# A change to a kernel

A Trainium2 kernel in raw Bass. Each change is traced through the code before it is run; then its result is given, and at the end why.

## The inputs

From the reference program:

~~~python
kernel_name = 'mk_decoder_preln_d1_seqx_r2_84d666'
~~~

The reference program's inputs, by name, type and shape:

~~~text
x: float32 [16, 100, 512]
ctx_1024: float32 [16, 722, 512]
L0_attn_WQ: float32 [512, 2048]
L0_attn_bQ: float32 [2048]
L0_attn_WK: float32 [512, 512]
L0_attn_bK: float32 [512]
L0_attn_WV: float32 [512, 2048]
L0_attn_bV: float32 [2048]
L0_attn_WO: float32 [512, 512]
L0_attn_bO: float32 [512]
L0_attn_sink_scalars: float32 [64]
L0_attn_v_nulls: float32 [64, 32]
L0_xattn_Wq: float32 [512, 512]
L0_xattn_bq: float32 [512]
L0_xattn_Wk: float32 [512, 512]
L0_xattn_bk: float32 [512]
L0_xattn_Wv: float32 [512, 512]
L0_xattn_bv: float32 [512]
L0_xattn_Wo: float32 [512, 512]
L0_xattn_bo: float32 [512]
L0_ffn_w_freq_real: float32 [512, 512]
L0_ffn_w_freq_imag: float32 [512, 512]
L0_ffn_bias: float32 [512]
~~~

## The kernel

This version passes the check below. Parts that the changes do not touch are left out, as marked.

~~~python
from contextlib import ExitStack
import numpy as np
import concourse.bass as bass
import concourse.mybir as mybir
F32 = mybir.dt.float32
F32R = mybir.dt.float32r
ALU = mybir.AluOpType
ACT = mybir.ActivationFunctionType
AX = mybir.AxisListType
B, T, D, KV = 16, 100, 512, 722
DH, NH, NBR = 32, 16, 4
CC = D // 128
BRANCHES = [(16, 0), (128, 16), (128, 0), (256, 144)]
LIVE = [br for br, (high, low) in enumerate(BRANCHES) if low < T]
NL = len(LIVE)
assert LIVE == list(range(NL)) and NL == NBR - 1
# ... lines 17 to 19 left out
RMS_EPS = float(np.finfo(np.float32).eps)
# ... lines 21 to 26 left out
    def count(self, per, k):
        n = self.const * per + k
        return n if self.reg is None else self.reg * (self.factor * per) + n
def need(eng, sem, value):
    if not isinstance(value, int) or value > 0:
        eng.wait_ge(sem, value)
def settle(eng):
    eng.nop(nofuse=True)
class Order:
    def __init__(self, eng, sem):
        self.eng, self.sem, self.n = eng, sem, 0
    def mark(self, ins):
        ins.then_inc(self.sem, 1)
        self.n += 1
        return self.n
# ... lines 42 to 52 left out
def row_stats(dve, order, x, stats, mv, done):
    order.after(order.mark(dve.bn_stats(stats, x)))
    order.after(order.mark(dve.bn_aggr(mv, stats)))
    dve.tensor_scalar(mv[:, 1:2], mv[:, 1:2], LN_EPS, None, ALU.add).then_inc(done, 1)
FOLDS = ("pp", "mp", "pm", "mm")
EVEN, BETWEEN, ODD = slice(0, D // 2 + 1), slice(1, D // 2), slice(D // 2 + 1, D)
class Early:
    def __init__(self, nc, A, ctx):
        self.signs_in, self.w_in = (ctx.enter_context(nc.semaphore(n)) for n in ("early_signs_in", "early_w_in"))
        self.fold_in = [ctx.enter_context(nc.semaphore(f"early_fold_in{c}")) for c in range(CC)]
        with ExitStack() as below:
            sb = lambda n, s: below.enter_context(nc.sbuf_tensor("early_" + n, s, F32))
# ... lines 65 to 68 left out
    def load(self, sp):
        A = self.A
        sp.dma_start(self.signs[:, :, :, :], A["fold_signs"]).then_inc(self.signs_in, 16)
        for c in range(CC):
            rows = slice(128 * c, 128 * c + 128)
# ... lines 74 to 79 left out
def self_program(nc, A, early, x1_dram, y3_dram):
    NQ = NL * D
# ... lines 82 to 85 left out
    HK = 4
    CAP = HK * NL
    RING = NH * NL * T // D
    SV = 2
    with ExitStack() as ctx:
        sb = lambda n, s, d=F32: ctx.enter_context(nc.sbuf_tensor("sa_" + n, s, d))
        ps = lambda n, s: ctx.enter_context(nc.psum_tensor("sa_" + n, s, F32))
        sem = lambda n: ctx.enter_context(nc.semaphore("sa_" + n))
        heads = lambda t, n: t.rearrange("p (h d) -> p h d", h=n)
        WqkH, WqkL = sb("WqkH", [128, CC, NQK], F32R), sb("WqkL", [128, CC, NQK], F32R)
        WvH, WvL = sb("WvH", [128, CC, SV * D], F32R), sb("WvL", [128, CC, SV * D], F32R)
        Wv, WO = sb("Wv", [128, CC, (NBR - SV) * D]), sb("WO", [128, CC, D])
        ident = sb("ident", [128, 128])
        cos, sin = sb("cos", [T, DH // 2]), sb("sin", [T, DH // 2])
        bias_qk, bias_o = sb("bias_qk", [T, NQK]), sb("bias_o", [T, D])
        bv3, vn3, es3, k3, r3, cb = (sb(n, [128, CC]) for n in ("bv3", "vn3", "es3", "k3", "r3", "cb"))
        bvl = sb("bvl", [128, NL, CC])
        xin, xn = sb("xin", [T, D]), sb("xn", [T, D])
        xres_all, x1_all = sb("xres", [T + 1, D]), sb("x1", [T + 1, D])
        xres, x1 = xres_all[0:T, :], x1_all[0:T, :]
        stats, mv, rstd = sb("stats", [T, 6]), sb("mv", [T, 2]), sb("rstd", [T, 1])
        xT = sb("xT", [128, CC, T])
        xTh, xTl = sb("xTh", [128, CC, T], F32R), sb("xTl", [128, CC, T], F32R)
        xsum, out3 = sb("xsum", [128, CC, B]), sb("out3", [128, CC, B])
        qk, rq, ss = sb("qk", [T, NQK]), sb("rq", [T, NQK]), sb("ss", [T, HEADS])
        minus_half, step = sb("minus_half", [T, HEADS]), sb("step", [1, 1])
        tmp = sb("tmp", [T, HEADS * DH // 2])
# ... lines 113 to 120 stand in the diff
        x_in, xres_in, x1_out = sem("x_in"), sem("xres_in"), sem("x1_out")
        setup_in = sem("setup_in")
        ident_in, bias_in, bulk_in = sem("ident_in"), sem("bias_in"), sem("bulk_in")
        dve_order, pool_order = sem("dve_order"), sem("pool_order")
        staged = [sem(f"staged{r}") for r in range(RING)]
        hi_made, lo_made = sem("hi_made"), sem("lo_made")
        sink_steps, null_weights, null_values = sem("sink_steps"), sem("null_weights"), sem("null_values")
        xn_ready, y3_ready, y3_mm, y3_out = (sem(n) for n in ("xn_ready", "y3_ready", "y3_mm", "y3_out"))
        var_ready, rstd_ready, ss_ready, norm_ready = (sem(n) for n in ("var_ready", "rstd_ready", "ss_ready", "norm_ready"))
        xT_mm, xT_hi, xT_copy, xT_lo, sum_ready = (sem(n) for n in ("xT_mm", "xT_hi", "xT_copy", "xT_lo", "sum_ready"))
        v3_mm, out3_ready = sem("v3_mm"), sem("out3_ready")
        qk_mm, qk_ready, sq_ready, roped = sem("qk_mm"), sem("qk_ready"), sem("sq_ready"), sem("roped")
# ... lines 133 to 141 stand in the diff
        QKU = len(UNITS)
        UNITS += [(A["WV"], piece(n), WvH, WvL, c, piece(n)) for n in range(SV) for c in range(CC)]
        stage = [E[:, :, :, :].rearrange("p h n q -> p (h n q)")[:, piece(u)] for u in range(RING)]
        null = slice(96, T + 1)
        NULLS = T + 1 - 96
        row = rb[null, :, :].rearrange("p n q -> p (n q)")
        null_bias = [xres_all[null, :], x1_all[null, :], row[:, 0:D]]
        sinks0, tanh0, exp0 = (row[:, D + 64 * n:D + 64 * n + NH * NL] for n in range(3))
        BIAS = [
            (bias_qk[:, 0:NQ], A["bQ"][0:1, 0:NQ].broadcast_to((T, NQ))),
            (bias_qk[:, NQ:NQK], A["bK"][0:1, :].broadcast_to((T, D))),
            (cos[:, :], A["cos"]), (sin[:, :], A["sin"]),
        ]
        SETUP = [
            (bv3[:, :], A["bV_cols"][:, NL * CC:]),
            (vn3[:, :], A["v_nulls_cols"][:, NL * CC:]),
            (es3[:, :], A["sinks_cols"][:, NL * CC:]),
            (sinks0, A["sinks"][0:1, 0:NL * NH].broadcast_to((NULLS, NL * NH))),
            (V[null, :, :].rearrange("p n d -> p (n d)"), A["v_nulls"][0:1, 0:NQ].broadcast_to((NULLS, NQ))),
        ]
        SETUP += [(t, A["bV"][0:1, D * n:D * n + D].broadcast_to((NULLS, D))) for n, t in enumerate(null_bias)]
        SETUP += [(bvl[:, n, :], A["bV_cols"][:, CC * n:CC * n + CC]) for n in range(NL)]
        BULK = [(Wv[:, c, :], A["WV"][128 * c:128 * c + 128, SV * D:]) for c in range(CC)]
# ... lines 165 to 176 stand in the diff
            body(At(0), cur=True, prev=False, nxt=True, far=True)
            body(At(1), cur=True, prev=True, nxt=True, far=True)
            for n in range(2, B - 2):
                body(At(n), cur=True, prev=True, nxt=True, far=True)
            body(At(B - 2), cur=True, prev=True, nxt=True, far=False)
            body(At(B - 1), cur=True, prev=True, nxt=False, far=False)
            body(At(B), cur=False, prev=True, nxt=False, far=False)
        def batch_of(dram, b, n):
            i = b.const + n if b.reg is None else b.reg + (b.const + n)
            return dram[bass.ds(i, 1)].rearrange("o t d -> (o t) d")
        @block.sync
        def _(sp):
            sp.dma_start(xin[:, :], A["x"][0]).then_inc(x_in, 16)
            sp.dma_start(ident[:, :], A["ident"]).then_inc(ident_in, 16)
            for u, (w, cols, _, _, c, _) in enumerate(UNITS):
                if u >= RING:
                    sp.wait_ge(hi_made, u - RING + 1)
                    sp.wait_ge(lo_made, u - RING + 1)
                sp.dma_start(stage[u % RING], w[128 * c:128 * c + 128, cols]).then_inc(staged[u % RING], 16)
            def body(b, cur, prev, nxt, far):
                if far:
                    need(sp, xn_ready, b.count(1, 2))
# ... lines 199 to 202 left out
                if prev:
                    if b.const == 1:
                        sp.wait_ge(null_values, NL)
                    need(sp, x1_ready, b.count(1, -1))
# ... lines 207 to 210 left out
                    sp.wait_ge(x1_ready, b.count(1, 0))
# ... lines 212 to 218 left out
        def _(pool):
            order = Order(pool, pool_order)
            order.mark(pool.memset(minus_half[:, :], -0.5))
# ... lines 222 to 225 left out
            def nulls():
                pool.wait_ge(setup_in, 16 * len(SETUP))
                pool.drain()
                for n in range(NL):
                    need(pool, null_values, n)
                    pool.tensor_tensor(V[null, n, :], V[null, n, :], null_bias[n], ALU.subtract).then_inc(null_values, 1)
                pool.wait_ge(null_values, NL)
            def body(b, cur, prev, nxt, far):
                bn = b.next()
                def mask(g):
                    pool.wait_ge(e_ready, b.count(NH, 4 * g + 4))
                    order.mark(pool.tensor_tensor(step[:, :], minus_half[0:1, 0:1], minus_half[0:1, 0:1], ALU.mult))
                    for br in LIVE:
                        high, low = BRANCHES[br]
                        part = E[0:T, 4 * g:4 * g + 4, br, :]
                        windows = [(-low, 1)] + ([(high - 1, -1)] if high < T else [])
                        for base, sign in windows:
# ... lines 243 to 248 left out
                            else:
                                order.mark(ins)
# ... lines 251 to 278 left out
        def _(act):
            def highs(units):
                for u in units:
                    _, _, high, _, c, to = UNITS[u]
                    act.wait_ge(staged[u % RING], 16 * (u // RING + 1))
                    act.activation(high[:, c, to], stage[u % RING], ACT.Copy).then_inc(hi_made, 1)
            def null_exps():
                act.wait_ge(setup_in, 16 * len(SETUP))
                act.activation(tanh0, sinks0, ACT.Tanh).then_inc(sink_steps, 1)
                act.activation(r3[:, :], es3[:, :], ACT.Tanh).then_inc(sink_steps, 1)
                act.wait_ge(sink_steps, 2)
                act.activation(exp0, tanh0, ACT.Exp).then_inc(sink_steps, 1)
                act.activation(es3[:, :], r3[:, :], ACT.Exp).then_inc(sink_steps, 1)
                act.wait_ge(sink_steps, 4)
                act.wait_ge(lo_made, len(UNITS))
                for br in range(NL):
                    w = exp0[:, NH * br:NH * br + NH].unsqueeze(2).broadcast_to((NULLS, NH, T))
                    act.activation(E[null, :, br, :], w, ACT.Copy).then_inc(null_weights, 1)
            def body(b, cur, prev, nxt, far):
                bn = b.next()
                def value(br):
# ... lines 300 to 316 stand in the diff
                    if cur and g == 1:
                        value(2)
                    if cur:
                        act.wait_ge(hT_mm, b.count(QC // 4, g + 1))
                        act.activation(qkTh[:, 4 * g:4 * g + 4, :], heads(pp[:, hT_bank(g), 0:4 * T], 4),
                                       ACT.Copy).then_inc(hT_hi, 1)
                    if nxt and g == 1:
                        act.wait_ge(xT_mm, bn.count(1, 1))
                        act.activation(xTh[:, :, :], heads(pt[:, 0:CC * T], CC), ACT.Copy).then_inc(xT_hi, 1)
                if nxt and not cur:
                    highs(range(2, 3 * CC))
                for g in range(QB + 1):
                    if nxt and not cur and 0 < g < QB:
                        highs(range((g + 1) * CC + CC, (g + 2) * CC + CC))
                    if cur and g < NH // 4:
                        for h in range(4 * g, 4 * g + 4):
                            act.wait_ge(s_mm, b.count(NH, h + 1))
                            act.activation(E[0:T, h, :, :], heads(pq[0:T, h % 4, 0:NL * T], NL), ACT.Exp).then_inc(e_ready, 1)
                    if nxt and g:
                        n = g - 1
                        if n == 0:
                            need(act, hT_mm, bn.count(QC // 4, 0))
                        act.wait_ge(qk_ready, bn.count(QB, g))
                        act.activation(rq[:, D * n:D * n + D], qk[:, D * n:D * n + D], ACT.Square).then_inc(sq_ready, 1)
                if nxt and not cur:
                    null_exps()
            each_batch(act, body)
        @block.vector
        def _(dve):
            order = Order(dve, dve_order)
            then = lambda ins: order.after(order.mark(ins))
            def lows(units):
                for u in units:
                    _, _, high, low, c, to = UNITS[u]
# ... lines 351 to 361 stand in the diff
                then(dve.tensor_tensor(cb[:, :], cb[:, :], bvl[:, 2, :], ALU.add))
                then(dve.tensor_scalar(cb[:, :], cb[:, :], 1.0 / NBR, None, ALU.mult))
                dve.wait_ge(sink_steps, 4)
                then(dve.tensor_tensor(k3[:, :], es3[:, :], vn3[:, :], ALU.mult))
                then(dve.scalar_tensor_tensor(k3[:, :], bv3[:, :], float(T), k3[:, :], ALU.mult, ALU.add))
                then(dve.tensor_scalar(r3[:, :], es3[:, :], float(T), float(NBR), ALU.add, ALU.mult))
                then(dve.reciprocal(r3[:, :], r3[:, :]))
            half = DH // 2
            seg = lambda t, n: heads(t[:, D * n:D * n + D], NH)
            cos3, sin3 = (t[:, :].unsqueeze(1).broadcast_to((T, NH, half)) for t in (cos, sin))
            ta, tb = (heads(tmp[:, NH * half * n:NH * half * (n + 1)], NH) for n in range(2))
            def body(b, cur, prev, nxt, far):
                bn = b.next()
                def rope(n):
                    q, r = seg(qk, n), seg(rq, n)
                    even, odd = q[:, :, 0:DH:2], q[:, :, 1:DH:2]
                    first, second = r[:, :, 0:half], r[:, :, half:DH]
                    dve.wait_ge(norm_ready, bn.count(QB, n + 1))
                    then(dve.tensor_tensor(q, q, ss[:, NH * n:NH * n + NH].unsqueeze(2).broadcast_to((T, NH, DH)), ALU.mult))
                    order.mark(dve.tensor_tensor(ta, odd, sin3, ALU.mult))
                    whole = order.mark(dve.tensor_tensor(first, even, cos3, ALU.mult))
                    order.mark(dve.tensor_tensor(tb, odd, cos3, ALU.mult))
                    turned = order.mark(dve.tensor_tensor(second, even, sin3, ALU.mult))
                    order.after(whole)
                    order.mark(dve.tensor_tensor(first, first, ta, ALU.subtract))
# ... lines 387 to 392 left out
                def normalised(n):
                    need(dve, xT_mm, n)
# ... lines 395 to 405 left out
                def squares(n):
# ... lines 407 to 409 left out
                    if n < NL:
                        then(ins)
                        ins = dve.tensor_scalar(part, part, 1.0 / DH, RMS_EPS, ALU.mult, ALU.add)
                    ins.then_inc(ss_ready, 1)
                def turned():
                    dve.wait_ge(xT_hi, bn.count(1, 1))
                    dve.tensor_copy(xT[:, :, :], heads(pt[:, 0:CC * T], CC)).then_inc(xT_copy, 1)
                    dve.wait_ge(xT_copy, bn.count(1, 1))
                    dve.tensor_tensor(xTl[:, :, :], xT[:, :, :], xTh[:, :, :].bitcast(F32), ALU.subtract).then_inc(xT_lo, 1)
                def summed():
                    at = bn.const if bn.reg is None else bn.reg + bn.const
                    dve.tensor_reduce(xsum[:, :, bass.ds(at, 1)], xT[:, :, :], AX.X, ALU.add).then_inc(sum_ready, 1)
                if nxt and not cur:
# ... lines 423 to 427 left out
                    lows(range(2, CC))
                    lows(range(CC, 2 * CC))
                    dve.wait_ge(bias_in, 16 * len(BIAS))
                    biased(0)
                    lows(range(2 * CC, 3 * CC))
                    squares(0)
                    biased(1)
                    lows(range(3 * CC, 4 * CC))
                    squares(1)
                    biased(2)
                    lows(range(QKU, QKU + 2))
                    squares(2)
                    biased(3)
                    lows(range(QKU + 2, QKU + CC))
                    squares(3)
                    rope(0)
                    lows(range(QKU + CC, len(UNITS)))
                    rope(1)
                    statistics(1)
                    summed()
# ... lines 448 to 462 stand in the diff
                if prev:
                    dve.wait_ge(num_used, b.count(NL, 2 - NL))
                    order.mark(dve.tensor_tensor(rb[:, 0, :], rb[:, 0, :], rb[:, 1, :], ALU.add))
                    dve.wait_ge(num_used, b.count(NL, 0))
                    order.after(order.n)
                    dve.tensor_tensor(rb[:, 0, :], rb[:, 0, :], rb[:, 2, :], ALU.add).then_inc(ctx_ready, 1)
                if cur:
                    low(2)
                    low(3)
                if nxt:
                    turned()
                if prev:
                    need(dve, x1_out, b.count(16, -16))
                    dve.wait_ge(xres_in, b.count(16, 0))
                    dve.wait_ge(y_mm, b.count(1, 0))
                    dve.tensor_tensor(x1[:, :], pw[0:T, :], xres[:, :], ALU.add).then_inc(x1_ready, 1)
                if not (cur or nxt or far):
                    dve.wait_ge(y3_mm, 1)
                    dve.tensor_tensor(xn[0:B, :], pp[0:B, 0, :], bias_o[0:B, :], ALU.add).then_inc(y3_ready, 1)
                if nxt:
                    summed()
                    biased(0)
                    biased(1)
                    squares(0)
                    biased(2)
                    squares(1)
                    biased(3)
                    squares(2)
                    squares(3)
                    rope(0)
                if far:
                    statistics(b.const + 2)
                if nxt:
                    rope(1)
                if cur and not nxt:
                    each = lambda t: t[:, :].unsqueeze(2).broadcast_to((128, CC, B))
                    dve.wait_ge(v3_mm, 1)
                    then(dve.tensor_tensor(out3[:, :, :], pw[:, 0:CC * B].rearrange("p (c b) -> p c b", c=CC),
# ... lines 501 to 509 stand in the diff
                if far:
                    normalised(b.const + 2)
                if cur and not prev:
                    constants()
                order.finish()
            each_batch(dve, body)
        @block.tensor
        def _(pe):
            pe.wait_ge(ident_in, 16)
            def value(br):
                for c in range(CC):
                    if br < SV:
                        last = split3(pe, pp[0:T, v_bank(br), :], xTh[:, c, :], xTl[:, c, :],
                                      WvH[:, c, piece(br)], WvL[:, c, piece(br)], c == 0, c == CC - 1)
                    else:
                        last = pe.matmul(pp[0:T, v_bank(br), :], xT[:, c, :], Wv[:, c, piece(br - SV)],
                                         start=c == 0, stop=c == CC - 1)
                last.then_inc(v_mm, 1)
            def body(b, cur, prev, nxt, far):
                bn = b.next()
                def turn(g):
                    pe.wait_ge(roped, b.count(QB, g + 1))
                    if g == 0:
                        pe.wait_ge(v_ready, b.count(NL, 2))
                    elif g == 2:
                        pe.wait_ge(v_ready, b.count(NL, 3))
                    else:
                        pe.wait_ge(hT_lo, b.count(QC // 4, (g + 1) // 2))
                    for i in range(4):
# ... lines 539 to 557 stand in the diff
                    if not prev:
                        pe.wait_ge(bulk_in, 16 * len(BULK))
                    value(2)
# ... lines 561 to 567 stand in the diff
                if cur:
# ... lines 569 to 575 stand in the diff
                    last.then_inc(y_mm, 1)
                if not (cur or nxt or far):
                    pe.wait_ge(out3_ready, 1)
                    pe.wait_ge(v_ready, NL * B)
                    for c in range(CC):
                        last = pe.matmul(pp[0:B, 0, :], out3[:, c, :], WO[:, c, :], start=c == 0, stop=c == CC - 1)
                    last.then_inc(y3_mm, 1)
                if cur:
                    pe.wait_ge(hT_lo, b.count(QC // 4, QC // 4))
                for n in range(QB):
                    if cur:
                        for h in range(4 * n, 4 * n + 4):
                            if h < 4:
                                need(pe, num_used, b.count(NL, 0))
                            else:
                                pe.wait_ge(e_ready, b.count(NH, h - 3))
                            rows, g = slice(DH * (h % 4), DH * (h % 4) + DH), h // 4
                            q = lambda t: t[rows, g:NL * 4:4, :]
                            k = lambda t: t[rows, NL * 4 + g, :]
                            split3(pe, heads(pq[0:T, h % 4, 0:NL * T], NL), k(qkTh), k(qkTl), q(qkTh), q(qkTl),
                                   True, True).then_inc(s_mm, 1)
                    if nxt:
# ... lines 598 to 603 left out
                        cols = slice(D * n, D * n + D)
                        for c in range(CC):
                            last = split3(pe, pp[0:T, qk_bank(n), :], xTh[:, c, :], xTl[:, c, :],
                                          WqkH[:, c, cols], WqkL[:, c, cols], c == 0, c == CC - 1)
                        last.then_inc(qk_mm, 1)
                if cur and not nxt:
                    pe.wait_ge(sum_ready, B)
                    pe.wait_ge(x1_ready, b.count(1, 0))
                    for o in range(CC):
                        for c in range(CC):
                            at = NQ - SV * D + 128 * o
                            last = pe.matmul(pw[:, B * o:B * o + B], Wv[:, c, at:at + 128], xsum[:, c, :],
                                             start=c == 0, stop=c == CC - 1)
                    last.then_inc(v3_mm, 1)
                if nxt:
                    for br in range(SV):
                        if not cur:
                            pe.wait_ge(lo_made, QKU + CC * br + CC)
                        pe.wait_ge(qk_ready, bn.count(QB, QB - 1 + br))
                        value(br)
                if cur:
                    pe.wait_ge(v_ready, b.count(NL, NL))
                    pe.wait_ge(masked, b.count(1, 1))
# ... lines 627 to 649 stand in the diff
    def __init__(self, i):
        self.i = i
        self.rest = i == 12
        self.g, self.t = divmod(i, 3)
        self.rows = 4 * self.REST if self.rest else 128
        self.dims = 128 if self.rest else 2 * DH
    def blocks(self):
        if self.rest:
            return [(DH * g, slice(self.REST * g, self.REST * (g + 1)), 3 * DH, g, slice(T - self.REST, T))
                    for g in range(4)]
        out = []
        for n in range(2):
            h = self.t + n
            lo, hi = max(128 * self.t, T * h), min(128 * self.t + 128, T * h + T)
            out.append((DH * n, slice(lo - 128 * self.t, hi - 128 * self.t), DH * h, self.g, slice(lo - T * h, hi - T * h)))
        return out
def cross_program(nc, A, early, x1_dram, y3_dram, out_dram):
    NT = 13
    STEPS = [[Tile(i) for i in range(NT)][2 * s:2 * s + 2] for s in range(7)]
    TILES = [t for s in STEPS for t in s]
# ... lines 670 to 675 left out
    SLICES = [(half, kind, n) for half in range(2) for kind, n in
              [("K", g) for g in range(4)] + [("V", 3 * half + k) for k in range(3)]]
# ... lines 678 to 683 left out
    with ExitStack() as ctx:
        sb = lambda n, s, d=F32: ctx.enter_context(nc.sbuf_tensor("ca_" + n, s, d))
        ps = lambda n, s: ctx.enter_context(nc.psum_tensor("ca_" + n, s, F32))
        sem = lambda n: ctx.enter_context(nc.semaphore("ca_" + n))
        chunks = lambda t, n: t.rearrange("p (c d) -> p c d", c=n)
        KH, K32, KL, V = [None, None], [None, None], [None, None], [None, None]
        def own(p):
            KH[p] = sb(f"KH{p}", [128, CC, KV], F32R)
            with ExitStack() as below:
                K32[p] = below.enter_context(nc.sbuf_tensor(f"ca_K32{p}", [128, CC, KV], F32))
            KL[p] = sb(f"KL{p}", [128, CC, KV], F32R)
            V[p] = sb(f"V{p}", [128, KC, D])
# ... lines 696 to 698 left out
        S = [sb(f"S{r}", [128, KV]) for r in range(SLOTS)]
# ... lines 700 to 702 left out
        folded, spread = early.fold["pp"], early.fold["mp"]
        WkH, WkL, WvH, WvL = (sb(n, [128, CC, D], F32R) for n in ("WkH", "WkL", "WvH", "WvL"))
        WqT, WoT = sb("WqT", [128, CC, D]), sb("WoT", [128, CC, D])
        ident = sb("ident", [128, 128])
# ... lines 707 to 715 left out
        REST = Tile.REST
# ... lines 717 to 731 left out
        NUM, DEN = 0, 2 * T
# ... lines 733 to 756 left out
        y_mm, x2_ready, x2f_ready, f_mm, out_ready = (
            sem(n) for n in ("y_mm", "x2_ready", "x2f_ready", "f_mm", "out_ready"))
        SETUP = [(ident[:, :], A["ident"]), (tail_keys[:, :], A["tail_keys"]),
# ... lines 760 to 762 left out
                 (bias_o[:, :], A["xbo"][0:1, :].broadcast_to((T, D))),
                 (bias_f[:, :], A["ffn_bias"][0:1, :].broadcast_to((T, D)))]
# ... lines 765 to 827 left out
        def _(sp):
            def load_context(b, half):
                k0, kn = HALVES[half]
                i = b.const + 1 if b.reg is None else b.reg * b.factor + (b.const + 1)
                for piece in range(2):
                    need(sp, ctx_hi, b.next().count(4, 2 * half + piece - 1))
                    need(sp, ctx_lo, b.next().count(4, 2 * half + piece - 1))
                    src = A["ctxT"][bass.ds(i, 1), 256 * piece:256 * piece + 256, k0:k0 + kn]
                    sp.dma_start(raw[:, piece, :, 0:kn], src.rearrange("o (c p) k -> p (o c) k", p=128)).then_inc(ctx_in[piece], 16)
            def rest_queries(b):
                sp.wait_ge(zeroed, 4)
                need(sp, s_mm, b.count(NT, 0))
# ... lines 840 to 852 left out
            def body(b, par, tiles, prev, nxt):
# ... lines 854 to 858 left out
                if nxt:
                    need(sp, x1T_mm, b.count(1, 1))
# ... lines 861 to 879 left out
        def _(pool):
            for i in range(B):
                pool.dma_start(x1_dram[i], y3_dram[i:i + 1, :].broadcast_to((T, D)),
# ... lines 883 to 886 left out
            order.mark(pool.memset(minus_half[:, :], -0.5))
            order.mark(pool.memset(minus_one[:, :], -1.0))
# ... lines 889 to 896 left out
            def context_low(bn, piece):
                kn, cs = HALVES[piece // 2][1], slice(2 * (piece % 2), 2 * (piece % 2) + 2)
# ... lines 899 to 903 left out
            def shifts(tb, tp, t):
                r, rows = ring(t, tp), slice(0, t.rows)
# ... lines 906 to 908 left out
            def weights(tb, tp, t):
                r, rows = ring(t, tp), slice(0, t.rows)
# ... lines 911 to 914 left out
            def inverse(tb, tp, t):
                r, k, rows = ring(t, tp), slot(tb, t), slice(0, t.rows)
                ob, oi = slot_before(tb, t)
                need(pool, o_mm, parts_done(ob, Tile(oi)))
# ... lines 919 to 922 left out
            def scales(done):
                order.after(order.mark(pool.tensor_scalar(rstd[:, :], squares[:, :], 1.0 / D, LN_EPS, ALU.mult, ALU.add)))
                order.after(order.mark(pool.tensor_tensor(rstd[:, :], rstd[:, :], minus_half[:, :], ALU.pow)))
                pool.tensor_tensor(center[:, :], away[:, :], rstd[:, :], ALU.mult).then_inc(done, 1)
            def place_output(tb, tp, t):
# ... lines 928 to 930 left out
                if n == 0:
                    need(pool, y_mm, tb.count(1, 0))
                pool.wait_ge(o_kept, tb.count(GROUPS, n + 1))
                pool.tensor_tensor(ctxT[:, n, :], NR[:, 0, :], NR[:, 1, :], ALU.mult).then_inc(ot_ready, 1)
            def query_low(bn):
                pool.drain()
                for h in range(4):
                    rows, cols = slice(DH * h, DH * h + DH), slice(T * h, T * h + T)
                    pool.wait_ge(q_hi, bn.count(4, h + 1))
                    need(pool, q_lo, bn.count(4, h))
# ... lines 941 to 989 left out
        def _(pe):
# ... lines 991 to 997 left out
            for c in range(CC):
                pe.wait_ge(spread_ready, c + 1)
                for k in range(CC):
                    last = pe.matmul(acc[:, k, :], early.dft[:, c, 128 * k:128 * k + 128], spread[:, c, :],
# ... lines 1002 to 1007 left out
            def project(bn, pn, n):
# ... lines 1009 to 1012 left out
                need(pe, kv_out, bn.count(NSL, n - 1))
                cH, cL = context_of(bn, half)
                for c in range(CC):
                    if kind == "K":
                        cols = slice(128 * k, 128 * k + 128)
                        last = split3(pe, pF[:, n % 2, 0:kn], WkH[:, c, cols], WkL[:, c, cols],
                                      cH[:, c, 0:kn], cL[:, c, 0:kn], c == 0, c == CC - 1)
                    else:
                        keys = slice(KEY0[k] - k0, KEY0[k] - k0 + 128)
# ... lines 1022 to 1024 left out
            def transposed(x, done):
                for c in range(CC):
                    last = pe.transpose(pX[:, T * c:T * c + T], x[:, 128 * c:128 * c + 128], ident[0:T, 0:T])
                last.then_inc(done, 1)
            def score(tb, tp, t):
# ... lines 1030 to 1036 left out
                need(pe, s_ready, tb.count(NT, t.i))
                parts = [(slice(0, 512 - SPLIT), slice(SPLIT, 512)), (slice(512 - SPLIT, KV), slice(512, KV + SPLIT))]
                for keys, cols in parts:
# ... lines 1040 to 1042 left out
                    else:
                        rows = slice(128 * t.t, 128 * t.t + 128)
# ... lines 1045 to 1047 left out
            def weights_T(tb, tp, t):
                pe.wait_ge(p_ready, tb.count(NT, t.i + 1))
                need(pe, pt_ready, tb.count(NT, t.i))
                for k in range(KC):
                    last = pe.transpose(pT[:, 128 * k:128 * k + t.rows],
                                        S[slot(tb, t)][0:t.rows, KEY0[k]:KEY0[k] + 128], ident[0:t.rows, 0:t.rows])
                last.then_inc(pt_mm, 1)
            def rest_values(tb, tp, t):
# ... lines 1056 to 1059 left out
                pe.matmul(pO[3 * DH:128, DEN:DEN + n], rZ[0:n, r:r + 1].broadcast_to((n, DH)), ident[0:n, 0:n],
                          start=True, stop=True)
                for g in range(4):
                    at = NUM + REST * g
                    for k in range(KC):
                        last = pe.matmul(pO[3 * DH:128, at:at + REST], V[tp][:, k, 128 * g + 3 * DH:128 * g + 128],
                                         PT[t.i % 2][:, k, REST * g:REST * g + REST], start=k == 0, stop=k == KC - 1)
                last.then_inc(o_mm, 1)
            def strip_order(sizes):
                at, order = {}, []
                for n, (strip, columns) in enumerate(sizes):
                    for k in range(KC):
                        order.append((at.get(strip, 0), n, k))
                        at[strip] = at.get(strip, 0) + columns
                return [(n, k) for _, n, k in sorted(order)]
            def values(one, two):
# ... lines 1076 to 1081 left out
                need(pe, o_kept, tb.count(GROUPS, sum(x.t == 2 for x in TILES[:t.i])))
# ... lines 1083 to 1085 left out
                for tb, tp, t, (_, cols, to, g, q) in blocks:
                    r, at = slot(tb, t), T * (g % 2)
                    pe.matmul(pO[to:to + DH, DEN + at + q.start:DEN + at + q.stop],
                              rZ[:, r:r + 1].broadcast_to((128, DH)), ident[:, cols], start=True, stop=True)
                for n, k in strip_order([(x[2], x[4].stop - x[4].start) for _, _, _, x in blocks]):
                    tb, tp, t, (_, cols, to, g, q) = blocks[n]
                    at = T * (g % 2)
                    last = pe.matmul(pO[to:to + DH, NUM + at + q.start:NUM + at + q.stop],
                                     V[tp][:, k, 128 * g + to:128 * g + to + DH], PT[t.i % 2][:, k, cols],
# ... lines 1095 to 1097 left out
            def body(b, par, tiles, prev, nxt):
                bn = b.next()
                for s in range(7):
# ... lines 1101 to 1107 left out
                    if s == 5 and prev:
# ... lines 1109 to 1112 left out
                        pe.matmul(pX[0:T, :], ident[0:T, 0:T], x2[:, :], start=False, stop=True).then_inc(f_mm, 1)
# ... lines 1114 to 1126 left out
                    if s == 2 and tiles and not prev:
                        pe.wait_ge(q_ready, bn.count(CC, CC))
                        for c in range(CC):
                            ins = pe.matmul(pX[0:T, :], bv[:, c:c + 1].broadcast_to((128, T)), WoT[:, c, :],
                                            start=c == 0, stop=c == CC - 1)
                        ins.then_inc(bias_mm, 1)
                    if s == 2 and prev:
# ... lines 1134 to 1139 left out
                        pe.matmul(pX[0:T, :], ident[0:T, 0:T], x2[:, :], start=False, stop=True).then_inc(y_mm, 1)
# ... lines 1141 to 1156 left out
        def _(act):
            act.wait_ge(early.w_in, 16 * len(WSPLIT))
            for u, (wh, _, c) in enumerate(WSPLIT):
                act.activation(wh[:, c, :], early.staged[u][:, :], ACT.Copy).then_inc(w_hi, 1)
            for c in range(CC):
                act.wait_ge(spread_mm, c + 1)
                act.activation(spread[:, c, :], acc[:, CC + c, :], ACT.Copy).then_inc(spread_ready, 1)
# ... lines 1164 to 1166 left out
            def context_high(bn, piece):
                kn, cs = HALVES[piece // 2][1], slice(2 * (piece % 2), 2 * (piece % 2) + 2)
# ... lines 1169 to 1172 left out
                act.activation(high[:, cs, 0:kn], raw[:, piece % 2, :, 0:kn], ACT.Copy).then_inc(ctx_hi, 1)
            def keep(bn, pn, n):
                half, kind, k = slice_of(bn, n)
                act.wait_ge(kv_mm, bn.count(NSL, n + 1))
                if kind == "V":
                    scale = tail_keys[:, 0:1] if k == KC - 1 else 1.0
                    act.activation(V[pn][:, k, :], pF[:, n % 2, :], ACT.Copy, scale=scale).then_inc(kv_out, 1)
# ... lines 1180 to 1184 left out
                act.activation(KH[pn][:, k, k0:k0 + kn], whole, ACT.Copy).then_inc(k_hi, 1)
            def exps_left(tb, tp, t):
                r, rows = ring(t, tp), slice(0, t.rows)
# ... lines 1188 to 1192 left out
                need(act, rz_ready, ob.count(NT, oi + 1))
                act.activation(top[r][rows, :], top[r][rows, :], ACT.Exp, bias=shift[rows, r:r + 1],
                               scale=SCALE, accum_out=Z[rows, r:r + 1]).then_inc(z_ready, 1)
            def exps(tb, tp, t):
                r, rows = ring(t, tp), slice(0, t.rows)
# ... lines 1198 to 1201 left out
            def keep_scores(tb, tp, t):
                ob, oi = slot_before(tb, t)
                need(act, pt_mm, ob.count(NT, oi + 1))
                act.wait_ge(s_mm, tb.count(NT, t.i + 1))
                act.activation(S[slot(tb, t)][0:t.rows, :], scores[0:t.rows, :], ACT.Copy).then_inc(s_ready, 1)
            def keep_weights_T(tb, tp, t):
                need(act, o_mm, tb.count(PARTS, 2 * (t.i - t.i % 2)))
                act.wait_ge(pt_mm, tb.count(NT, t.i + 1))
                act.activation(PT[t.i % 2][:, :, 0:t.rows], chunks(pT[:, 0:KC * 128], KC)[:, :, 0:t.rows],
                               ACT.Copy).then_inc(pt_ready, 1)
            def keep_output(tb, tp, t):
# ... lines 1213 to 1215 left out
                need(act, ot_ready, tb.count(GROUPS, n))
# ... lines 1217 to 1221 left out
                act.activation(out, src, ACT.Copy).then_inc(o_kept, 1)
            def first_total(bn):
                act.wait_ge(x_in, bn.count(16, 16))
                need(act, xn2_ready, bn.count(1, -2))
                need(act, out_ready, bn.count(1, -2))
                act.activation(pX[0:T, :], xin[:, :], ACT.Copy, accum_out=total[:, 0:1]).then_inc(total1_ready, 1)
# ... lines 1228 to 1234 left out
            def body(b, par, tiles, prev, nxt):
                bn, pn = b.next(), 1 - par
                for s in range(7):
# ... lines 1238 to 1247 left out
                    if s == (5 if tiles else 2) and nxt:
                        need(act, s_mm, b.count(NT, NT - 1 if tiles else 0))
                        act.wait_ge(q_ready, bn.count(CC, CC))
                        for h in range(4):
                            rows = slice(DH * h, DH * h + DH)
                            act.activation(QH[rows, :, T * h:T * h + T], qT[rows, :, :], ACT.Copy).then_inc(q_hi, 1)
# ... lines 1254 to 1265 left out
                    if s == 1 and nxt:
                        act.wait_ge(x1T_mm, bn.count(1, 1))
                        act.activation(xT[:, :, :], chunks(pX[:, 0:CC * T], CC), ACT.Copy).then_inc(x1T_ready, 1)
# ... lines 1269 to 1287 left out
                    if s == 0 and not tiles and nxt:
                        for c in range(CC):
                            act.wait_ge(M_mm, c + 1)
                            act.activation(M[:, c, :], acc[:, c, :], ACT.Copy, scale=1.0 / D).then_inc(M_ready, 1)
                    for x in slices(s, 1, b, par, tiles, nxt):
                        keep(*x)
                    if s == 2 and prev:
                        act.wait_ge(y_mm, b.count(1, 0))
                        act.activation(x2[:, :], pX[0:T, :], ACT.Copy, accum_out=total[:, 0:1]).then_inc(x2_ready, 1)
                    if s == 1 and tiles:
                        act.wait_ge(rq_in, b.count(64, 64))
                        act.activation(RH[:, :], R32[:, :], ACT.Copy).then_inc(r_hi, 1)
# ... lines 1300 to 1304 left out
                    if s == 4 and prev:
                        act.wait_ge(x2T_mm, b.count(1, 1))
                        act.activation(xT[:, :, :], chunks(pX[:, 0:CC * T], CC), ACT.Copy).then_inc(x2T_ready, 1)
# ... lines 1308 to 1313 left out
                    if s == 6 and prev:
                        act.wait_ge(f_mm, b.count(1, 0))
                        act.activation(x2[:, :], pX[0:T, :], ACT.Copy).then_inc(out_ready, 1)
# ... lines 1317 to 1320 left out
        def _(dve):
# ... lines 1322 to 1324 left out
            for c in range(CC):
                dve.wait_ge(early.fold_in[c], 16 * (len(FOLDS) + 1))
                done = {0: order.mark(dve.tensor_scalar(folded[:, c, EVEN], folded[:, c, EVEN], signs[:, c, 0, 0:1],
                                                        None, ALU.mult))}
                for f in (1, 2, 3):
                    for kind in range(2):
# ... lines 1331 to 1333 left out
                        ins = dve.scalar_tensor_tensor(
                            folded[:, c, cols], fold[FOLDS[f]][:, c, cols], signs[:, c, f, kind:kind + 1],
                            folded[:, c, cols], ALU.mult, ALU.add)
                        done[kind] = order.mark(ins)
# ... lines 1338 to 1345 left out
            def first_context_low(bn, piece):
                kn, cs = HALVES[piece // 2][1], slice(2 * (piece % 2), 2 * (piece % 2) + 2)
# ... lines 1348 to 1351 left out
            def first_query_low():
                dve.wait_ge(zeroed, 4)
                for h in range(4):
                    rows, cols = slice(DH * h, DH * h + DH), slice(T * h, T * h + T)
# ... lines 1356 to 1358 left out
            def body(b, par, tiles, prev, nxt):
                bn, pb = b.next(), b.next(-1)
                for s in range(7):
# ... lines 1362 to 1366 left out
                    for tb, tp, t in cur:
                        r, rows = ring(t, tp), slice(0, t.rows)
                        ob, oi = before(tb, t, RING)
                        need(dve, z_ready, ob.count(NT, oi + 1))
                        dve.wait_ge(s_ready, tb.count(NT, t.i + 1))
                        dve.max(top[r][rows, 0:8], S[slot(tb, t)][rows, :]).then_inc(peaked, 1)
                    for k in range(TOPK // 8):
                        for tb, tp, t in cur:
                            r, rows = ring(t, tp), slice(0, t.rows)
                            if k:
# ... lines 1377 to 1380 left out
                                n_of[t.i] = order.mark(dve.max(top[r][rows, 8 * k:8 * k + 8], W[r][rows, :]))
                        for tb, tp, t in cur:
                            r, rows = ring(t, tp), slice(0, t.rows)
                            eight = top[r][rows, 8 * k:8 * k + 8]
                            if k == 0:
                                ob, oi = before(tb, t, RING)
                                need(dve, p_ready, ob.count(NT, oi + 1))
# ... lines 1388 to 1394 left out
                            else:
                                n_of[t.i] = order.mark(ins)
# ... lines 1397 to 1420 left out
def kernel(**inputs):
# ... lines 1422 to 1443 left out
    arrays = {
        "cos": f32(np.cos(rope)), "sin": f32(np.sin(rope)), "ident": np.eye(128, dtype=np.float32),
# ... lines 1446 to 1467 left out
~~~

## The check

Each version is built for the chip and then run in the instruction-level simulator with its race detector on. The run must end, and the outputs must be finite and agree with the reference within bounds. A version can fail by a data race, a semaphore race, a deadlock, NaN or inf, wrong values, a read of memory that it has not written, or a refusal by the build. The simulator fills memory that was never written with NaN and refuses most reads of bytes that still belong to an earlier tile.

## Change 1, to the kernel above

~~~diff
--- before.py
+++ after.py
@@ -113,8 +113,8 @@
         qkTh, qkTl = sb("qkTh", [128, QC, T], F32R), sb("qkTl", [128, QC, T], F32R)
         E = sb("E", [128, NH, NL, T])
         V = sb("V", [T + 1, NL, D])
-        pick = sb("pick", [T + 1, 64 + DH])
-        rden, rb = sb("rden", [128, T]), sb("rb", [128, NL, CC * T])
+        fours = sb("fours", [T + 1, DH])
+        rb = sb("rb", [128, NL, CC * T])
         ctxT = rb[:, 0, :].rearrange("p (c q) -> p c q", c=CC)
         pp, pq = ps("pp", [128, 2, 512]), ps("pq", [128, 4, 512])
         pt, pw = ps("pt", [128, 512]), ps("pw", [128, 512])
@@ -133,9 +133,9 @@
         v_mm, v_ready = sem("v_mm"), sem("v_ready")
         hT_mm, hT_hi, hT_lo = sem("hT_mm"), sem("hT_hi"), sem("hT_lo")
         s_mm, e_ready, masked = sem("s_mm"), sem("e_ready"), sem("masked")
-        den_mm, rden_ready, rb_mm, rb_ready = sem("den_mm"), sem("rden_ready"), sem("rb_mm"), sem("rb_ready")
+        den_mm, den_ready = sem("den_mm"), sem("den_ready")
         num_mm, num_used, ctx_ready = sem("num_mm"), sem("num_used"), sem("ctx_ready")
-        pick_ready, y_mm, x1_ready = sem("pick_ready"), sem("y_mm"), sem("x1_ready")
+        fours_ready, y_mm, x1_ready = sem("fours_ready"), sem("y_mm"), sem("x1_ready")
         piece = lambda n: slice(D * n, D * n + D)
         UNITS = [(A["WQ"] if n < NL else A["WK"], piece(n if n < NL else 0), WqkH, WqkL, c, piece(n))
                  for n in range(QB) for c in range(CC)]
@@ -165,12 +165,7 @@
         BULK += [(WO[:, :, :], A["WO"].rearrange("(c p) o -> p c o", p=128)),
                  (bias_o[:, :], A["bO"][0:1, :].broadcast_to((T, D)))]
         v_bank, qk_bank, hT_bank = (lambda br: br % 2), (lambda n: n % 2), (lambda g: (1, 1, 0, 1)[g])
-        def picker(c):
-            return pick[:, 64:64 + DH] if c == 0 else pick[:, DH - 1 - c:2 * DH - 1 - c]
-        def spread(c, k):
-            at = DH * k + c
-            return ident[DH * k:DH * k + DH, at:at + 1].broadcast_to((DH, DH))
-        rb_bank = [pq[:, 3, T:T + CC * T], pt[:, 0:CC * T], pw[:, 0:CC * T]]
+        den_bank = [pq[:, 3, T:T + CC * T], pt[:, 0:CC * T], pw[:, 0:CC * T]]
         block = ctx.enter_context(nc.Block())
         def each_batch(eng, body):
             body(At(-1), cur=False, prev=False, nxt=True, far=True)
@@ -300,17 +295,12 @@
                     act.wait_ge(v_mm, b.count(NL, br + 1))
                     act.activation(V[0:T, br, :], pp[0:T, v_bank(br), :], ACT.Copy).then_inc(v_ready, 1)
                 if cur:
-                    need(act, num_mm, b.count(HK, 0))
+                    need(act, num_mm, b.count(NL * HK, 0))
                     if not prev:
                         act.wait_ge(null_values, NL)
                         act.wait_ge(null_weights, NL)
                     value(0)
                     value(1)
-                if prev:
-                    need(act, y_mm, b.count(1, -1))
-                    for n in range(NL):
-                        act.wait_ge(rb_mm, b.count(HK * NL, HK * (n + 1 - NL)))
-                        act.activation(rb[:, n, :], rb_bank[n], ACT.Copy).then_inc(rb_ready, 1)
                 if nxt and not cur:
                     highs(range(2))
                 for g in range(QC // 4):
@@ -351,11 +341,6 @@
                     dve.wait_ge(hi_made, u + 1)
                     dve.tensor_tensor(low[:, c, to], stage[u % RING], high[:, c, to].bitcast(F32),
                                       ALU.subtract).then_inc(lo_made, 1)
-            def picks():
-                then(dve.memset(pick[:, 0:64 + CAP], 0.0))
-                order.mark(dve.memset(pick[:, DH - 1:DH], float(NBR)))
-                order.mark(dve.memset(pick[:, 64:65], float(NBR)))
-                dve.memset(pick[:, 64 + CAP:64 + DH], float(NBR)).then_inc(pick_ready, 1)
             def constants():
                 dve.wait_ge(setup_in, 16 * len(SETUP))
                 then(dve.tensor_tensor(cb[:, :], bvl[:, 0, :], bvl[:, 1, :], ALU.add))
@@ -448,15 +433,18 @@
                     rope(2)
                     rope(3)
                     normalised(1)
-                    picks()
+                    dve.memset(fours[:, :], float(NBR)).then_inc(fours_ready, 1)
                     order.finish()
                     return
                 if cur:
                     low(0)
                 if prev:
-                    dve.wait_ge(num_mm, b.count(HK, 0))
+                    need(dve, y_mm, b.count(1, -1))
                     for n in range(NL):
-                        dve.wait_ge(rb_ready, b.count(NL, n + 1 - NL))
+                        dve.wait_ge(den_mm, b.count(NL * HK, HK * (n + 1 - NL)))
+                        dve.reciprocal(rb[:, n, :], den_bank[n]).then_inc(den_ready, 1)
+                        dve.wait_ge(num_mm, b.count(NL * HK, HK * (n + 1 - NL)))
+                        dve.wait_ge(den_ready, b.count(NL, n + 1 - NL))
                         dve.tensor_tensor(rb[:, n, :], pq[:, n, 0:CC * T], rb[:, n, :], ALU.mult).then_inc(num_used, 1)
                 if cur:
                     low(1)
@@ -501,9 +489,6 @@
                                            each(k3), ALU.add))
                     then(dve.tensor_tensor(out3[:, :, :], out3[:, :, :], each(r3), ALU.mult))
                     dve.tensor_tensor(out3[:, :, :], out3[:, :, :], each(cb), ALU.add).then_inc(out3_ready, 1)
-                if cur:
-                    dve.wait_ge(den_mm, b.count(HK, HK))
-                    dve.reciprocal(rden[:, :], pq[:, 3, 0:T]).then_inc(rden_ready, 1)
                 if nxt:
                     rope(2)
                     rope(3)
@@ -539,19 +524,6 @@
                         last = pe.transpose(pp[:, hT_bank(g), T * i:T * i + T],
                                             rq[:, 128 * (4 * g + i):128 * (4 * g + i) + 128], ident[0:T, 0:T])
                     last.then_inc(hT_mm, 1)
-                if prev:
-                    pe.wait_ge(rden_ready, b.count(1, 0))
-                    if not cur:
-                        pe.wait_ge(out3_ready, 1)
-                    settle(pe)
-                    for n in range(NL):
-                        for g in range(CC):
-                            for k in range(HK):
-                                rows = slice(DH * k, DH * k + DH)
-                                last = pe.matmul(rb_bank[n][rows, T * g:T * g + T], spread(NL * g + n, k),
-                                                 rden[rows, :], start=True, stop=True)
-                                if g == CC - 1:
-                                    last.then_inc(rb_mm, 1)
                 if cur:
                     turn(0)
                     pe.wait_ge(v_ready, b.count(NL, 1))
@@ -561,7 +533,7 @@
                     turn(1)
                 if nxt:
                     pe.wait_ge(xn_ready, bn.count(1, 1))
-                    need(pe, rb_ready, b.count(NL, 0))
+                    need(pe, den_ready, b.count(NL, 0))
                     for c in range(CC):
                         last = pe.transpose(pt[:, T * c:T * c + T], xn[:, 128 * c:128 * c + 128], ident[0:T, 0:T])
                     last.then_inc(xT_mm, 1)
@@ -569,7 +541,7 @@
                     turn(2)
                     turn(3)
                 if prev:
-                    pe.wait_ge(rb_ready, b.count(NL, 0))
+                    pe.wait_ge(den_ready, b.count(NL, 0))
                     pe.wait_ge(ctx_ready, b.count(1, 0))
                     for c in range(CC):
                         last = pe.matmul(pw[0:T, :], ctxT[:, c, :], WO[:, c, :], start=c == 0, stop=c == CC - 1)
@@ -627,23 +599,26 @@
                     if not prev:
                         pe.wait_ge(null_values, NL)
                         pe.wait_ge(null_weights, NL)
-                        pe.wait_ge(pick_ready, 1)
-                    for c in range(CAP):
-                        g, n = divmod(c, NL)
-                        for k in range(HK):
-                            last = pe.matmul(pq[DH * k:DH * k + DH, 3, 0:T], picker(c), E[0:T + 1, HK * g + k, n, :],
-                                             start=c == 0, stop=c == CAP - 1)
-                            if c == CAP - 1:
-                                last.then_inc(den_mm, 1)
-                    for c in range(CAP):
-                        g, n = divmod(c, NL)
-                        for k in range(HK):
-                            h = HK * g + k
-                            last = pe.matmul(pq[DH * k:DH * k + DH, n, T * g:T * g + T],
-                                             V[0:T + 1, n, DH * h:DH * h + DH], E[0:T + 1, h, n, :],
-                                             start=True, stop=True)
-                            if c == CAP - 1:
-                                last.then_inc(num_mm, 1)
+                        pe.wait_ge(fours_ready, 1)
+                    if prev:
+                        pe.wait_ge(x1_ready, b.count(1, 0))
+                    if not nxt:
+                        pe.wait_ge(out3_ready, 1)
+                    for n in range(NL):
+                        for g in range(CC):
+                            for k in range(HK):
+                                last = pe.matmul(den_bank[n][DH * k:DH * k + DH, T * g:T * g + T], fours[:, :],
+                                                 E[0:T + 1, HK * g + k, n, :], start=True, stop=True)
+                                if g == CC - 1:
+                                    last.then_inc(den_mm, 1)
+                        for g in range(CC):
+                            for k in range(HK):
+                                h = HK * g + k
+                                last = pe.matmul(pq[DH * k:DH * k + DH, n, T * g:T * g + T],
+                                                 V[0:T + 1, n, DH * h:DH * h + DH], E[0:T + 1, h, n, :],
+                                                 start=True, stop=True)
+                                if g == CC - 1:
+                                    last.then_inc(num_mm, 1)
             each_batch(pe, body)
 class Tile:
     REST = 4 * T - 3 * 128
~~~

### Trace

**Step 1. Hunks in order.**
- Allocation: `pick` and `rden` go, `fours` [101, 32] comes; `rb` keeps its shape.
- Semaphores: `rden_ready`, `rb_mm`, `rb_ready`, `pick_ready` go; `den_ready`, `fours_ready` come.
- `picker` and `spread` go; `rb_bank` becomes `den_bank`: pq bank 3 columns 100:500, `pt` 0:400, `pw` 0:400.
- ACT: the `num_mm` threshold becomes 12b; its PSUM-to-`rb` copies go.
- DVE: `picks()` becomes one memset; the prev block takes reciprocals from `den_bank`; the end-of-body `den_mm` wait and the `rden` reciprocal go.
- PE: the broadcast block goes; the `pt` and `pw` waits use `den_ready`; the denominator and numerator loops run per n, with new `x1_ready` and `out3_ready` waits.

**Step 2. Space and operands.** Per partition, `fours` costs 128 bytes, while `pick` cost 384 and `rden` 400, so SBUF shrinks. The denominator matmul has stationary `fours` [101, 32] and moving `E[0:101, h, n, :]` [101, 100], both fp32, giving 32 rows at partition 32k in PSUM. That is a legal column tile, and 100 columns stay in one bank (bank 3 ends at column 500 of 512). `dve.reciprocal` reads PSUM and writes SBUF; the multiply has one PSUM input and one SBUF input. Both are allowed for VectorE.

**Step 3. Values.** Each `fours` column is 4.0, so every row of block k receives 4·sum over 101 keys of E for head 4g+k. The numerator lies at the same rows and columns of bank n. The result is num/(4·den), summed over three branches by the existing adds. The old path put NBR in `pick` and broadcast the reciprocal, so the arithmetic agrees. All four k and four g are written, so the 128×400 read is initialised. Can `start=True` harm neighbours? The Trainium skill's PSUM page says it clears bits and not data in the bank and quadrants; each matmul is a complete group, so nothing later accumulates onto a cleared sum.

**Step 4. Counts.** Body b (cur) raises `den_mm` and `num_mm` by 12 each, four per n. In prev body b, DVE waits for 12b−8, 12b−4 and 12b. For b=1 these are 4, 8, 12; for b=8, 88, 92, 96; for b=16, 184, 188, 192, the final total. `den_ready` waits are 3b−2, 3b−1, 3b, each following its own increment: 1, 2, 3 at b=1 and 46, 47, 48 at b=16. PE waits for 3b before the `pt` transposes and before the y matmul. At b=−1 and b=0 the `need` before the transposes has nothing positive to wait for. Only PE raises the first two semaphores and only DVE raises the third, so no foreign increment can meet a wait.

**Step 5. Bank 3 and banks 0 to 2.** May the denominator overwrite scores still being read? PE passes `pe.wait_ge(masked, b.count(1, 1))` first; Pool's `mask` waits on `e_ready` for every group, so the exps have finished reading pq. The next scores with h<4 need `num_used` ≥ 3b, raised after both the reciprocal and the product of each n. Bank 3's reciprocal is confirmed by `den_ready` before the n=0 product. Could DVE read bank 3 while PE writes it? After the fourth `den_mm`, PE moves to bank 0, then `pt`, bank 1, `pw`, bank 2, and never returns in that batch. In body 16, where DVE starts without `low(0)`, each read still addresses a finished bank.

**Step 6. `pt`.** In body b with nxt, `pt` holds transposed xn for b+1, read by ACT into `xTh` and DVE into `xT`. Is that finished before the n=1 denominators? The waits in lines 598 to 603 are left out, but PE also executes `pe.wait_ge(qk_ready, bn.count(QB, QB - 1 + br))`. DVE produces those `biased` results after `turned()`, which waits on `xT_hi` and on `xT_copy`. Both readers are closed. With nxt false (b=15), the previous reader is the reciprocal of body 15, and `x1_ready` ≥ 15 follows y, which PE issued only after `den_ready` ≥ 45.

**Step 7. `pw`.** The y result is read by DVE into `x1`; the new `pe.wait_ge(x1_ready, b.count(1, 0))` covers it. At b=0 there is no y. At b=15 the v3 product also lies in `pw`; `out3_ready` is raised at the end of a marked DVE chain whose first instruction reads `pw`. PE raised `v3_mm` earlier in its own order, and nothing in `out3` depends on the new denominators, so no cycle appears. The `x1_ready` wait also comes after y on PE. In body 16, y overwrites `pw` after `den_ready` ≥ 48, and PE has already seen `out3_ready`.

**Step 8. `rb` reuse.** The reader of `ctxT` is y; DVE needs `y_mm` ≥ b−1 before the first reciprocal. That y waited on `ctx_ready`, whose add read `rb[:, 2, :]` after `order.after(order.n)` settled the add reading `rb[:, 1, :]`. At b=1 the need is 0; what protects null data in partitions 96:101? PE in body 0 waits `null_values` and `null_weights` for 3 each before raising `den_mm`, so Pool's use of `null_bias[2]` and ACT's use of `exp0` are finished when DVE sees 4.

**Step 9. V and E.** ACT now waits for 12b of `num_mm` before `value(0)`; the last numerator is the last PE matmul of the batch, and the TensorE page says matmuls complete in program order, so all reads of V and E, denominators included, are done.

**Step 10. Waits that left.** DVE's removed end-of-body `den_mm` wait had implied that old scores were read. Does `low(0)` now overwrite `qkTl` too early? It handles transposes which PE issues in the next body, after all score matmuls and numerators, so an `hT` completion closes this; the body of `low` itself is not printed. `rope(2)` and `rope(3)` are guarded by `norm_ready`, behind ACT's squares, which need `hT_mm` before overwriting `rq`. PE's removed `out3_ready` wait in body 16 moved to body 15. `settle(pe)` guarded reads of `rden`, which no longer exist.

**Step 11. `fours`.** It is memset by DVE in body −1 with `fours_ready`; PE waits for 1 at b=0 and nothing rewrites it.

**Step 12. Weighing.** No printed line leaves an access open or a wait unreachable. The riskiest new accesses are denominators into `pt` and `pw` before the body ends; the `qk_ready` chain and `x1_ready` plus `out3_ready` close them. The remaining doubt is in left-out lines such as `low`. The forecast is a pass.

Verdict before the run: it passes the check (chance of passing: 90 in 100).

### Result

The version passed the check. It also gave the right result on a Trainium2 chip.

## Why change 1 passed

A near version failed with a data race:

~~~text
PsumBankConflict: PSUM bank conflict (core 0): PE WRITE(sa_pw) and the earlier DVE READ(sa_pw) both use PSUM bank 7, partitions 0-31, and nothing orders them: the earlier instruction is DVE instruction #968 and engine PE is only synchronized with DVE instructions through #967.
Prior Instruction I-4039 : DVE TensorTensor wait:S[sa_v3_mm]>=1 out=[dt.float32@sa_out3_set:[[64, 128], [1, 64]]] in=[dt.float32@sa_pw_set:[[512, 128], [1, 64]], dt.float32@sa_k3_set:[[4, 128], [1, 4], [0, 16]]] op=AluOpType.add  update:S[sa_dve_order]++1
[cut]
~~~

From that version to this one:

~~~diff
--- before.py
+++ after.py
@@ -601,4 +601,8 @@
                         pe.wait_ge(null_weights, NL)
                         pe.wait_ge(fours_ready, 1)
+                    if prev:
+                        pe.wait_ge(x1_ready, b.count(1, 0))
+                    if not nxt:
+                        pe.wait_ge(out3_ready, 1)
                     for n in range(NL):
                         for g in range(CC):
~~~

The riskiest place is `pw` in the last batch body, where `cur and not nxt` holds (b = 15). PE puts the v3 product there in 64 columns and raises `v3_mm`. DVE reads it into `out3`. PE then writes the branch 2 denominators into `den_bank[2]`, which is `pw[:, 0:CC * T]`. The line that keeps this right is `pe.wait_ge(out3_ready, 1)`: `out3_ready` is raised at the end of the `then(...)` chain that begins with the read of `pw`.

The near version lacks both new waits. Its message names a PE write and DVE #968, a TensorTensor with `wait:S[sa_v3_mm]>=1`, a 64-column input from `sa_pw` and `sa_k3`. That is the first `out3` instruction, and PE was synchronised only through #967. The PE instruction is not printed; it is likely a branch 2 denominator matmul.

The deciding rule is stated by the message (same bank and partitions, nothing orders them) and by the Trainium skill's PSUM page, where two engines on one bank and quadrant collide.

`x1_ready` orders the read of y. In this body the v3 block already waits for it. In bodies with `nxt`, the `qk_ready` wait follows the `x1` add in DVE order, so this line is likely a second guard. Removing it alone was not run.

The trace in hindsight. The forecast was right, and step 7 decided it: it names both uses of `pw` and the two waits that close them, and finds no cycle through `out3_ready`. Steps 4 and 5 recount correctly, for instance 88, 92, 96 at b = 8 and 184, 188, 192 at b = 16. Step 10 rested on the left-out body of `low`, step 5 on the left-out line that raises `masked`, and step 6 set aside the left-out waits in lines 598 to 603. The pass settles these for the simulator, and the chip run gave the right result.

To carry over. When a change sends new matmul outputs into PSUM banks that other results borrow, list each bank's last reader in every body variant, the final one included, and find the PE wait that follows that read.
